# A change to a kernel

A Trainium2 kernel in raw Bass. Each change is traced through the code before it is run; then its result is given, and at the end why.

## The inputs

From the reference program:

~~~python
kernel_name = 'mk_xattn_ffn_d1_seqx_r8_f685d3'
~~~

The reference program's inputs, by name, type and shape:

~~~text
x: float32 [4, 256, 256]
ctx_512: float32 [4, 256, 64]
L0_xattn_Wq: float32 [64, 64]
L0_xattn_Wk: float32 [64, 64]
L0_xattn_gamma_raw: float32 []
L0_ffn_gate_w: float32 [8, 256]
L0_ffn_w1: float32 [8, 128, 256]
L0_ffn_w2: float32 [8, 256, 128]
L0_ffn_w3: float32 [8, 128, 256]
L0_ffn_ws1: float32 [128, 256]
L0_ffn_ws2: float32 [256, 128]
L0_ffn_ws3: float32 [128, 256]
~~~

## The kernel

This version passes the check below. Parts that the changes do not touch are left out, as marked.

~~~python
import concourse.bass as bass
from concourse import mybir
from contextlib import ExitStack
F32 = mybir.dt.float32
F32R = mybir.dt.float32r
ALU = mybir.AluOpType
ACT = mybir.ActivationFunctionType
P = 128
B = 4
N = 256
D = 256
DC = 64
HEADS = 4
T = N // P
KD = D // P
E = 8
INTER = 128
TOPK = int(N * 0.3)
SIM_SCALE = 1.0 / (float(DC // HEADS) ** 0.5 * HEADS)
LOWEST = -3.0e38
ROUNDS = (TOPK + 7) // 8
KTH = (TOPK - 1) % 8
WINDOW = 24
AIM = TOPK - WINDOW // 2 - 1
FIRST_PIVOT = 0.6
DENSITY = 118.0
FILL = 6
SLOTS = 1 + E // 2
def experts_of(slot):
    return [0] if slot == 0 else [2 * slot - 1, 2 * slot]
def attention_ffn(nc, x, ctxT, wqkT, gamma, gateT, w1t, w3t, w2t, ws1t, ws3t, ws2t, out):
    es = ExitStack()
    with es:
        def sb(name, shape, dt=F32):
            return es.enter_context(nc.sbuf_tensor(name, shape, dt))
        def pb(name):
            return es.enter_context(nc.psum_tensor(name, [P, 512], F32))
        def sem(name):
            return es.enter_context(nc.semaphore(name))
# ... lines 40 to 116 left out
        prod = sb("prod", [P, 512])
        gc = [sb(f"gc{i}", [P, 512]) for i in range(2)]
# ... lines 119 to 125 left out
        ps_c = pb("ps_c")
# ... lines 127 to 140 left out
        above_ready = sem("above_ready")
        gamma_tanh = sem("gamma_tanh")
        gamma_ready = sem("gamma_ready")
        gate_hi = sem("gate_hi")
        gate_ready = sem("gate_ready")
        w_hi = sem("w_hi")
        w_lo0 = sem("w_lo0")
        w_lo = sem("w_lo")
        qk_ready = sem("qk_ready")
        qk_copied = sem("qk_copied")
        sim_ready = sem("sim_ready")
        sim_copied = sem("sim_copied")
        tanh_ready = sem("tanh_ready")
        sig_ready = sem("sig_ready")
        stats0_ready = sem("stats0_ready")
# ... lines 156 to 172 left out
        zhi_ready = sem("zhi_ready")
        zlo_ready = sem("zlo_ready")
        logits_ready = sem("logits_ready")
        lgd_ready = sem("lgd_ready")
# ... lines 177 to 179 left out
        combT_copied = sem("combT_copied")
# ... lines 181 to 183 left out
        prod_ready = sem("prod_ready")
        spread_ready = sem("spread_ready")
        gc_ready = sem("gc_ready")
        ghi_ready = sem("ghi_ready")
        glo_ready = sem("glo_ready")
# ... lines 189 to 194 left out
        def _(sp):
            sp.dma_start(wqk_sb[:, :, :], wqkT).then_inc(ctx0_in, 16)
            sp.dma_start(ctx_sb[:, 0:N], ctxT[:, 0:N]).then_inc(ctx0_in, 16)
            sp.dma_start(x_sb[:, 0, :, :], x[0].rearrange("(t p) d -> p t d", p=P)).then_inc(x_in[0], 16)
            sp.dma_start(up_raw[:, 0, 0, :, :], ws1t).then_inc(w_in[0], 16)
            sp.dma_start(up_raw[:, 0, 1, :, :], ws3t).then_inc(w_in[0], 16)
            sp.dma_start(dn_raw[:, 0, :], ws2t).then_inc(w_in[0], 16)
            for s in range(1, SLOTS):
                e = 2 * s - 2
                sp.dma_start(up_raw[:, 1 + e:3 + e, 0, :, :], w1t[:, e:e + 2, :, :]).then_inc(w_in[s], 16)
                sp.dma_start(up_raw[:, 1 + e:3 + e, 1, :, :], w3t[:, e:e + 2, :, :]).then_inc(w_in[s], 16)
                sp.dma_start(dn_raw[:, 1 + e:3 + e, :], w2t[:, e:e + 2, :]).then_inc(w_in[s], 16)
                if s == 1:
                    sp.dma_start(ctx_sb[:, N:], ctxT[:, N:]).then_inc(ctx_in, 16)
            for b in range(1, B):
                sp.dma_start(x_sb[:, b, :, :], x[b].rearrange("(t p) d -> p t d", p=P)).then_inc(x_in[b], 16)
            for b in range(B):
                sp.wait_ge(fin_ready, b + 1)
                sp.dma_start(out[b].rearrange("(t p) d -> p t d", p=P), fin[b][:, :, :]).then_inc(out_done, 16)
            sp.wait_ge(out_done, 16 * B)
        @block.gpsimd
        def _(pool):
            done = [0]
            def link(ins):
                done[0] += 1
                ins.then_inc(pool_self, 1)
                pool.wait_ge(pool_self, done[0])
            def lower_parts(s):
                a, z_ = 2 * s - 1, 2 * s + 1
                pool.wait_ge(w_hi, 2 * s + 1)
                nc.gpsimd.tensor_tensor(up_lo[:, a:z_], up_raw[:, a:z_], up_hi[:, a:z_].bitcast(F32),
                                        ALU.subtract).then_inc(w_lo, 1)
                pool.wait_ge(w_hi, 2 * s + 2)
                nc.gpsimd.tensor_tensor(dn_lo[:, a:z_], dn_raw[:, a:z_], dn_hi[:, a:z_].bitcast(F32),
                                        ALU.subtract).then_inc(w_lo, 1)
            def norm1(b):
                pool.wait_ge(stats1_ready, b + 1)
                link(nc.gpsimd.tensor_scalar(var1[:, :], mv1[:, :, 1], 1e-5, None, ALU.add))
                link(nc.gpsimd.tensor_tensor(rs1[:, :], var1[:, :], minus_half[:, :], ALU.pow))
                if b == 0:
                    pool.wait_ge(gamma_ready, 1)
                link(nc.gpsimd.tensor_scalar(c1[:, :], rs1[:, :], g_rest[:, 0:1], None, ALU.mult))
                nc.gpsimd.tensor_scalar(sc1[:, :], c1[:, :], 1.0, None, ALU.add)
                link(nc.gpsimd.tensor_tensor(mc1[:, :], mv1[:, :, 0], c1[:, :], ALU.mult))
                link(nc.gpsimd.tensor_scalar(bi1[:, :], mc1[:, :], -1.0, None, ALU.mult))
                for t in range(T):
                    last = nc.gpsimd.tensor_scalar(ln1[:, t, :], x_sb[:, b, t, :], sc1[:, t:t + 1],
                                                   bi1[:, t:t + 1], ALU.mult, ALU.add)
                last.then_inc(norm1_done, 1)
            def deviation(b):
                pool.wait_ge(stats0_ready, b + 1)
                link(nc.gpsimd.tensor_tensor(dev[:, :], mv0[:, :, 1], plus_half[:, :], ALU.pow))
                nc.gpsimd.tensor_scalar(step[:, :], dev[:, :], 1.0 / DENSITY, None, ALU.mult).then_inc(step_ready, 1)
            def sigmoid(b):
                pool.wait_ge(tanh_ready, b + 1)
                nc.gpsimd.tensor_scalar(sig[b % 2][:, :, :], sig[b % 2][:, :, :], g_quarter[:, 0:1], g_quarter[:, 0:1],
                                        ALU.mult, ALU.add).then_inc(sig_ready, 1)
            def add_masked(b):
                pool.wait_ge(norm1_done, b + 1)
                pool.wait_ge(masked_ready, T * (b + 1))
                nc.gpsimd.tensor_tensor(base[:, :, :], ln1[:, :, :], masked[:, :, :],
                                        ALU.add).then_inc(base_ready, 1)
            def norm2(b):
                pool.wait_ge(stats2_ready, b + 1)
                link(nc.gpsimd.tensor_scalar(var2[:, :], mv2[:, :, 1], 1e-5, None, ALU.add))
                nc.gpsimd.tensor_tensor(rs2[:, :], var2[:, :], minus_half[:, :], ALU.pow).then_inc(rs2_ready, 1)
            def exps(b):
                pool.wait_ge(lgd_ready, b + 1)
                nc.gpsimd.tensor_tensor(ex[:, :, :], euler[:, :, :], lgd[:, :, :], ALU.pow).then_inc(exp_ready, 1)
            def low_g(b, s):
                i = SLOTS * b + s
                w = N * len(experts_of(s))
                pool.wait_ge(ghi_ready, i + 1)
                nc.gpsimd.tensor_tensor(g_lo[i % 3][:, :w], gc[i % 2][:, :w], g_hi[i % 3][:, :w].bitcast(F32),
                                        ALU.subtract).then_inc(glo_ready, 1)
            nc.gpsimd.memset(plus_half[:, :], 0.5)
            nc.gpsimd.memset(minus_half[:, :], -0.5)
# ... lines 272 to 286 left out
                if half == 0:
                    link(last)
            last.then_inc(pick_ready, 1)
            deviation(0)
            norm1(0)
            sigmoid(0)
            lower_parts(1)
            add_masked(0)
            deviation(1)
            norm2(0)
            sigmoid(1)
            norm1(1)
            exps(0)
            lower_parts(2)
            for b in range(B):
                low_g(b, 0)
                if b == 0:
                    lower_parts(3)
                low_g(b, 1)
                if b + 1 < B:
                    add_masked(b + 1)
                if b == 0:
                    lower_parts(4)
                low_g(b, 2)
                if b + 1 < B:
                    norm2(b + 1)
                if b + 2 < B:
                    deviation(b + 2)
                low_g(b, 3)
                if b + 2 < B:
                    sigmoid(b + 2)
                if b + 1 < B:
                    exps(b + 1)
                    low_g(b, 4)
                if b + 2 < B:
                    norm1(b + 2)
        @block.scalar
        def _(act):
            nc.scalar.preload_act_table(ACT.Silu)
            act.dma_start(gamma_sb[:, :], gamma.partition_broadcast(P)).then_inc(gamma_in, 16)
            act.dma_start(gate_sb[:, :, :], gateT).then_inc(gate_in, 16)
            def upper_parts(s):
                ps = experts_of(s)
                a, z_ = ps[0], ps[-1] + 1
                act.wait_ge(w_in[s], 48)
                nc.scalar.activation(up_hi[:, a:z_], up_raw[:, a:z_], ACT.Copy).then_inc(w_hi, 1)
                nc.scalar.activation(dn_hi[:, a:z_], dn_raw[:, a:z_], ACT.Copy).then_inc(w_hi, 1)
            def copy_qk(b):
                act.wait_ge(qk_ready, b + 1)
                for a in range(2):
                    nc.scalar.activation(qkT[:, a, :], ps_b[a * DC:(a + 1) * DC, 0:N], ACT.Copy)\
                        .then_inc(qk_copied, 1)
            def copy_scores(b):
                v = ps_b[:, :].rearrange("p (t n) -> p t n", t=T)
                if b >= 2:
                    act.wait_ge(masked_ready, T * (b - 1))
                for t in range(T):
                    act.wait_ge(sim_ready, b + 1)
                    nc.scalar.activation(scores[b % 2][:, t, :], v[:, t, :], ACT.Copy).then_inc(sim_copied, 1)
                nc.scalar.activation(sig[b % 2][:, :, :], v, ACT.Tanh, scale=SIM_SCALE / 2).then_inc(tanh_ready, 1)
            def high_z(b):
                act.wait_ge(zT_ready, b + 1)
                if b >= 2:
                    act.wait_ge(u_ready, SLOTS * (b - 1))
                nc.scalar.activation(z_hi[b % 2][:, :, :], ps_b[:, :].rearrange("p (k n) -> p k n", k=KD),
                                     ACT.Copy).then_inc(zhi_ready, 1)
            def copy_logits(b):
                act.wait_ge(lgT_ready, b + 1)
                nc.scalar.activation(lgT[:, :], ps_a[0:2 * E, 0:N], ACT.Copy).then_inc(lgT_copied, 1)
            def copy_combT(b):
                act.wait_ge(combT_ready, b + 1)
                if b >= 1:
                    act.wait_ge(spread_ready, 4 * b)
                nc.scalar.activation(combT[:, :], ps_a[0:2 * E, 0:N], ACT.Copy).then_inc(combT_copied, 1)
            def silu(b, s):
                i = SLOTS * b + s
                w = N * len(experts_of(s))
                act.wait_ge(h_ready, i + 1)
                if i >= 2:
                    act.wait_ge(prod_ready, i - 1)
                nc.scalar.activation(sil[i % 2][:, :w], ps_h[i % 2][:, :w], ACT.Silu).then_inc(silu_ready, 1)
            def high_g(b, s):
                i = SLOTS * b + s
                w = N * len(experts_of(s))
                if s == 0:
                    act.wait_ge(prod_ready, i + 1)
                else:
                    act.wait_ge(gc_ready, 4 * b + s)
                if i >= 3:
                    act.wait_ge(down_done, i - 2)
                nc.scalar.activation(g_hi[i % 3][:, :w], gc[i % 2][:, :w], ACT.Copy).then_inc(ghi_ready, 1)
            copy_qk(0)
            copy_scores(0)
# ... lines 380 to 383 left out
            upper_parts(1)
            copy_scores(1)
            act.wait_ge(gate_in, 16)
            nc.scalar.activation(gate_r[:, :, 0, :], gate_sb[:, :, :], ACT.Copy).then_inc(gate_hi, 1)
            upper_parts(2)
            act.wait_ge(pick_ready, 1)
            nc.scalar.activation(pick_r[:, :, :], pick[:, :, :], ACT.Copy).then_inc(pick_rounded, 1)
            upper_parts(3)
            upper_parts(4)
            high_z(0)
            copy_logits(0)
            for b in range(B):
                silu(b, 0)
                high_g(b, 0)
                if b + 2 < B:
                    copy_qk(b + 2)
                silu(b, 1)
                copy_combT(b)
                high_g(b, 1)
                if b + 2 < B:
                    copy_scores(b + 2)
                silu(b, 2)
                high_g(b, 2)
                silu(b, 3)
                if b + 1 < B:
                    high_z(b + 1)
                high_g(b, 3)
                if b + 1 < B:
                    copy_logits(b + 1)
                silu(b, 4)
                high_g(b, 4)
        @block.vector
        def _(dve):
            done = [0]
            near_mark = [0] * T
            def link(ins):
                done[0] += 1
                ins.then_inc(dve_self, 1)
                dve.wait_ge(dve_self, done[0])
            def stats(src, st, mv, ready):
                for t in range(T):
                    last = nc.vector.bn_stats(st[:, t, :], src[:, t, :])
                link(last)
                for t in range(T):
                    last = nc.vector.bn_aggr(mv[:, t, :], st[:, t, :])
                last.then_inc(ready, 1)
            def norm1(b):
                dve.wait_ge(x_in[b], 16)
                if b >= 1:
                    dve.wait_ge(norm1_done, b)
                stats(x_sb[:, b], st1, mv1, stats1_ready)
            def above_pivot(b, n):
                for t in range(T):
                    last = nc.vector.tensor_scalar(over[:, t, :], scores[b % 2][:, t, :], pivot[n][:, t:t + 1], 0.0,
                                                   ALU.is_gt, ALU.add, accum_out=count[:, t:t + 1])
                return last
            def score_stats(b):
                for t in range(T):
                    dve.wait_ge(sim_copied, T * b + t + 1)
                    last = nc.vector.bn_stats(st0[:, t, :], scores[b % 2][:, t, :])
                link(last)
                for t in range(T):
                    last = nc.vector.bn_aggr(mv0[:, t, :], st0[:, t, :])
                last.then_inc(stats0_ready, 1)
            def find_pivot(b):
                dve.wait_ge(stats0_ready, b + 1)
                dve.wait_ge(step_ready, b + 1)
                link(nc.vector.scalar_tensor_tensor(pivot[0][:, :], dev[:, :], FIRST_PIVOT, mv0[:, :, 0],
                                                    ALU.mult, ALU.add))
                link(above_pivot(b, 0))
                link(nc.vector.scalar_tensor_tensor(delta[:, :], count[:, :], float(AIM), step[:, :],
                                                    ALU.subtract, ALU.mult))
                link(nc.vector.tensor_tensor(pivot[1][:, :], pivot[0][:, :], delta[:, :], ALU.add))
            def drop_above(b):
                link(above_pivot(b, 1))
                link(nc.vector.scalar_tensor_tensor(left[:, :, :], over[:, :, :], LOWEST, scores[b % 2][:, :, :],
                                                    ALU.mult, ALU.add))
            def take_near(b, r):
                for t in range(T):
                    if r > 0:
                        dve.wait_ge(dve_self, near_mark[t])
                        nc.vector.match_replace(out=left[:, t, :], in_to_replace=near[:, t, 8 * r - 8:8 * r],
                                                in_values=left[:, t, :], imm_value=LOWEST).then_inc(dve_self, 1)
                        done[0] += 1
                        near_mark[t] = done[0]
                for t in range(T):
                    if r > 0:
                        dve.wait_ge(dve_self, near_mark[t])
                    nc.vector.max(near[:, t, 8 * r:8 * r + 8], left[:, t, :]).then_inc(dve_self, 1)
                    done[0] += 1
                    near_mark[t] = done[0]
            def pick_kth(b):
                dve.wait_ge(dve_self, near_mark[T - 1])
                dve.wait_ge(above_ready, 1)
                link(nc.vector.tensor_tensor(place[:, :, :], above[:, :, :],
                                             count[:, :].unsqueeze(2).broadcast_to([P, T, WINDOW]), ALU.is_equal))
                if b >= 1:
                    dve.wait_ge(hits_ready, b)
                nc.vector.tensor_reduce(hit[:, :], place[:, :, :], axis=mybir.AxisListType.XY, op=ALU.add)\
                    .then_inc(hit_ready, 1)
                last = nc.vector.tensor_tensor(kth_pick[:, :, :], near[:, :, :], place[:, :, :], ALU.mult)
                link(last)
                link(nc.vector.tensor_reduce(kth[:, :], kth_pick[:, :, :], axis=mybir.AxisListType.X, op=ALU.add))
            def check_hits(b):
                dve.wait_ge(hits_ready, b + 1)
                link(nc.vector.tensor_copy(hits[:, :], ps_a[0:1, 0:1]))
                all_hits = dve.value_load(hits[0:1, 0:1], min_val=0, max_val=N)
                with dve.If(all_hits < N):
                    n = 0
                    for r in range(ROUNDS):
                        src = scores[b % 2] if r == 0 else left
                        for t in range(T):
                            if r > 0:
                                dve.wait_ge(fallback[b], n - 1)
                            nc.vector.max(top8[:, t, :], src[:, t, :]).then_inc(fallback[b], 1)
                            n += 1
                        if r == ROUNDS - 1:
                            break
                        for t in range(T):
                            dve.wait_ge(fallback[b], n - 1)
                            nc.vector.match_replace(out=left[:, t, :], in_to_replace=top8[:, t, :],
                                                    in_values=src[:, t, :], imm_value=LOWEST)\
                                .then_inc(fallback[b], 1)
                            n += 1
                    dve.wait_ge(fallback[b], n)
                    nc.vector.tensor_copy(kth[:, :], top8[:, :, KTH]).then_inc(fallback[b], 1)
                    dve.wait_ge(fallback[b], n + 1)
            def mask(b):
                dve.wait_ge(sig_ready, b + 1)
                for t in range(T):
                    nc.vector.scalar_tensor_tensor(masked[:, t, :], scores[b % 2][:, t, :], kth[:, t:t + 1],
                                                   sig[b % 2][:, t, :], ALU.is_ge, ALU.mult).then_inc(masked_ready, 1)
            def lower_parts0():
                dve.wait_ge(w_hi, 1)
                nc.vector.tensor_tensor(up_lo[:, 0], up_raw[:, 0], up_hi[:, 0].bitcast(F32),
                                        ALU.subtract).then_inc(w_lo0, 1)
                dve.wait_ge(w_hi, 2)
                nc.vector.tensor_tensor(dn_lo[:, 0], dn_raw[:, 0], dn_hi[:, 0].bitcast(F32),
                                        ALU.subtract).then_inc(w_lo0, 1)
            def residual1(b):
                dve.wait_ge(maskT_ready, b + 1)
                dve.wait_ge(base_ready, b + 1)
                if b >= 2:
                    dve.wait_ge(fin_ready, b - 1)
                nc.vector.tensor_tensor(x1[b % 2][:, :, :], base[:, :, :],
                                        ps_a[:, :].rearrange("p (t n) -> p t n", t=T), ALU.add).then_inc(x1_ready, 1)
                dve.wait_ge(x1_ready, b + 1)
                stats(x1[b % 2], st2, mv2, stats2_ready)
            def norm2(b):
                dve.wait_ge(rs2_ready, b + 1)
                dve.wait_ge(stats2_ready, b + 1)
                for t in range(T):
                    nc.vector.tensor_scalar(z[:, t, :], x1[b % 2][:, t, :], mv2[:, t, 0:1], rs2[:, t:t + 1],
                                            ALU.subtract, ALU.mult).then_inc(z_ready, 1)
            def low_z(b):
                dve.wait_ge(zhi_ready, b + 1)
                nc.vector.tensor_tensor(z_lo[b % 2][:, :, :], ps_b[:, :].rearrange("p (k n) -> p k n", k=KD),
                                        z_hi[b % 2][:, :, :].bitcast(F32), ALU.subtract).then_inc(zlo_ready, 1)
            def route_a(b):
                dve.wait_ge(logits_ready, b + 1)
                link(nc.vector.tensor_copy(lgp[:, :, :, :],
                                           ps_a[:, 0:T * 2 * E].rearrange("p (t a e) -> p t a e", t=T, a=2)))
                link(nc.vector.tensor_tensor(lgx[:, :, 0:E], lgp[:, :, 0, :], lgp[:, :, 1, :], ALU.add))
                for t in range(T):
                    last = nc.vector.max(lg8[:, t, :], lgx[:, t, 0:E])
                link(last)
                nc.vector.tensor_copy(take[:, :, 0:2], lg8[:, :, 0:2]).then_inc(dve_self, 1)
                done[0] += 1
                if b >= 1:
                    dve.wait_ge(exp_ready, b)
                nc.vector.tensor_tensor(lgd[:, :, :], lgx[:, :, 0:E], lg8[:, :, 0:1].broadcast_to([P, T, E]),
                                        ALU.subtract).then_inc(lgd_ready, 1)
                dve.wait_ge(dve_self, done[0])
                for t in range(T):
                    last = nc.vector.match_replace(out=rest[:, t, :], in_to_replace=take[:, t, :],
                                                   in_values=lgx[:, t, :], imm_value=LOWEST)
                link(last)
                link(nc.vector.tensor_tensor(chosen[:, :, :], lgx[:, :, 0:E], rest[:, :, 0:E], ALU.not_equal))
            def route_b(b):
                dve.wait_ge(exp_ready, b + 1)
                nc.vector.tensor_reduce(exs[:, :], ex[:, :, :], axis=mybir.AxisListType.X, op=ALU.add)\
                    .then_inc(dve_self, 1)
                done[0] += 1
                nc.vector.tensor_tensor(exc[:, :, :], ex[:, :, :], chosen[:, :, :], ALU.mult)
                dve.wait_ge(dve_self, done[0])
                link(nc.vector.reciprocal(exr[:, :], exs[:, :]))
                link(nc.vector.tensor_tensor(comb[:, :, :], exc[:, :, :],
                                             exr[:, :].unsqueeze(2).broadcast_to([P, T, E]), ALU.mult))
                link(nc.vector.tensor_copy(comb_r[:, :, 0, :], comb[:, :, :]))
                nc.vector.tensor_tensor(comb_r[:, :, 1, :], comb[:, :, :], comb_r[:, :, 0, :].bitcast(F32),
                                        ALU.subtract).then_inc(comb_ready, 1)
            def gate_values(b, s):
                i = SLOTS * b + s
                w = N * len(experts_of(s))
                dve.wait_ge(silu_ready, i + 1)
                dve.wait_ge(u_ready, i + 1)
                if i >= 2:
                    dve.wait_ge(glo_ready, i - 1)
                if s == 0:
                    nc.vector.tensor_tensor(gc[i % 2][:, :w], sil[i % 2][:, :w], ps_u[i % 2][:, :w],
                                            ALU.mult).then_inc(prod_ready, 1)
                else:
                    nc.vector.tensor_tensor(prod[:, :w], sil[i % 2][:, :w], ps_u[i % 2][:, :w],
                                            ALU.mult).then_inc(prod_ready, 1)
                    dve.wait_ge(prod_ready, i + 1)
                    dve.wait_ge(spread_ready, 4 * b + s)
                    nc.vector.tensor_tensor(gc[i % 2][:, :w], prod[:, :w], ps_c[:, :w],
                                            ALU.mult).then_inc(gc_ready, 1)
            def low_g(b, s):
                i = SLOTS * b + s
                dve.wait_ge(gc_ready, 4 * b + s)
                dve.wait_ge(ghi_ready, i + 1)
                nc.vector.tensor_tensor(g_lo[i % 3][:, :], gc[i % 2][:, :], g_hi[i % 3][:, :].bitcast(F32),
                                        ALU.subtract).then_inc(glo_last, 1)
            def residual2(b):
                dve.wait_ge(down_done, SLOTS * (b + 1))
                nc.vector.tensor_tensor(fin[b][:, :, :], x1[b % 2][:, :, :],
                                        ps_y[:, :].rearrange("p (t d) -> p t d", t=T), ALU.add).then_inc(fin_ready, 1)
            norm1(0)
            score_stats(0)
            dve.wait_ge(gamma_tanh, 1)
            nc.vector.tensor_scalar(g_rest[:, :], g_tanh[:, :], -0.5, 0.5, ALU.mult, ALU.add)
            nc.vector.tensor_scalar(g_quarter[:, :], g_tanh[:, :], 0.125, 0.125, ALU.mult, ALU.add)\
                .then_inc(gamma_ready, 1)
            find_pivot(0)
            drop_above(0)
            for r in range(WINDOW // 8):
                take_near(0, r)
            pick_kth(0)
            check_hits(0)
            mask(0)
            score_stats(1)
            dve.wait_ge(gate_hi, 1)
            nc.vector.tensor_tensor(gate_r[:, :, 1, :], gate_sb[:, :, :], gate_r[:, :, 0, :].bitcast(F32),
                                    ALU.subtract).then_inc(gate_ready, 1)
            residual1(0)
            lower_parts0()
            norm2(0)
            norm1(1)
            find_pivot(1)
            low_z(0)
            drop_above(1)
            dve.wait_ge(consts_ready, 1)
            route_a(0)
            take_near(1, 0)
            gate_values(0, 0)
            route_b(0)
            take_near(1, 1)
            take_near(1, 2)
            pick_kth(1)
            for b in range(B):
                if b >= 1:
                    gate_values(b, 0)
                    route_b(b)
                gate_values(b, 1)
                if b >= 1:
                    residual2(b - 1)
                if b + 1 < B:
                    check_hits(b + 1)
                    mask(b + 1)
                gate_values(b, 2)
                if b + 1 < B:
                    residual1(b + 1)
                if b + 2 < B:
                    score_stats(b + 2)
                if b + 1 < B:
                    norm2(b + 1)
                if b + 2 < B:
                    find_pivot(b + 2)
                gate_values(b, 3)
                if b + 2 < B:
                    drop_above(b + 2)
                if b + 1 < B:
                    low_z(b + 1)
                if b + 2 < B:
                    take_near(b + 2, 0)
                if b + 1 < B:
                    route_a(b + 1)
                if b + 2 < B:
                    take_near(b + 2, 1)
                gate_values(b, 4)
                if b + 2 < B:
                    take_near(b + 2, 2)
                    pick_kth(b + 2)
                    norm1(b + 2)
            low_g(B - 1, SLOTS - 1)
            residual2(B - 1)
        @block.tensor
        def _(pe):
            def project(b):
                if b == 0:
                    pe.wait_ge(ctx0_in, 32)
                else:
                    pe.wait_ge(ctx_in, 16)
                    pe.wait_ge(tanh_ready, b)
                    if b >= 2:
                        pe.wait_ge(zlo_ready, b - 1)
                nc.tensor.matmul(ps_b[:, 0:N], wqk_sb[:, :, :].rearrange("p a c -> p (a c)"),
                                 ctx_sb[:, b * N:(b + 1) * N], start=True, stop=True).then_inc(qk_ready, 1)
            def similar(b):
                pe.wait_ge(qk_copied, 2 * b + 2)
                for t in range(T):
                    last = nc.tensor.matmul(ps_b[:, t * N:(t + 1) * N], qkT[:, 0, t * P:(t + 1) * P], qkT[:, 1, :],
                                            start=True, stop=True)
                last.then_inc(sim_ready, 1)
            def sum_hits(b):
                if b >= 1:
                    pe.wait_ge(combT_copied, b)
                pe.wait_ge(ident_ready, 2)
                pe.wait_ge(above_ready, 1)
                pe.wait_ge(hit_ready, b + 1)
                nc.tensor.matmul(ps_a[0:1, 0:1], ones[:, :], hit[:, :], start=True, stop=True).then_inc(hits_ready, 1)
            def transpose_masked(b):
                for t in range(T):
                    pe.wait_ge(masked_ready, T * b + t + 1)
                    for j in range(T):
                        last = nc.tensor.transpose(ps_a[:, j * N + t * P:j * N + (t + 1) * P],
                                                   masked[:, t, j * P:(j + 1) * P], ident[:, :])
                last.then_inc(maskT_ready, 1)
            def transpose_z(b):
                pe.wait_ge(tanh_ready, min(b + 2, B))
                for t in range(T):
                    pe.wait_ge(z_ready, T * b + t + 1)
                    for k in range(KD):
                        last = nc.tensor.transpose(ps_b[:, k * N + t * P:k * N + (t + 1) * P],
                                                   z[:, t, k * P:(k + 1) * P], ident[:, :])
                last.then_inc(zT_ready, 1)
            def logits(b):
                pe.wait_ge(zhi_ready, b + 1)
                if b == 0:
                    pe.wait_ge(gate_ready, 1)
                pe.wait_ge(zlo_ready, b + 1)
                pe.wait_ge(x1_ready, b + 1)
                n = 0
                for zz in (z_hi, z_lo):
                    for k in range(KD):
                        last = nc.tensor.matmul(ps_a[0:2 * E, 0:N], gate_r[:, k, :, :].rearrange("p a e -> p (a e)"),
                                                zz[b % 2][:, k, :], start=(n == 0), stop=(n == 2 * KD - 1))
                        n += 1
                last.then_inc(lgT_ready, 1)
            def transpose_logits(b):
                pe.wait_ge(lgT_copied, b + 1)
                for t in range(T):
                    last = nc.tensor.transpose(ps_a[:, t * 2 * E:(t + 1) * 2 * E], lgT[:, t * P:(t + 1) * P],
                                               ident[0:2 * E, 0:2 * E])
                last.then_inc(logits_ready, 1)
            def transpose_comb(b):
                pe.wait_ge(comb_ready, b + 1)
                for t in range(T):
                    last = nc.tensor.transpose(ps_a[0:2 * E, t * P:(t + 1) * P],
                                               comb_r[:, t, :, :].rearrange("p a e -> p (a e)").bitcast(F32),
                                               ident[:, :])
                last.then_inc(combT_ready, 1)
            def up(b, s):
                i = SLOTS * b + s
                if b == 0:
                    pe.wait_ge(w_hi, 2 * s + 2)
                    if s == 0:
                        pe.wait_ge(w_lo0, 2)
                    else:
                        pe.wait_ge(w_lo, 2 * s)
                if i >= 2:
                    pe.wait_ge(silu_ready, i - 1)
                    pe.wait_ge(prod_ready, i - 1)
                for a, (bank, ready) in enumerate(((ps_h, h_ready), (ps_u, u_ready))):
                    for n, e in enumerate(experts_of(s)):
                        dst = bank[i % 2][:, n * N:(n + 1) * N]
                        m = 0
                        for w, zz in ((up_hi, z_hi), (up_lo, z_hi), (up_hi, z_lo)):
                            if zz is z_lo:
                                pe.wait_ge(zlo_ready, b + 1)
                            for k in range(KD):
                                last = nc.tensor.matmul(dst, w[:, e, a, k, :], zz[b % 2][:, k, :],
                                                        start=(m == 0), stop=(m == 3 * KD - 1))
                                m += 1
                    last.then_inc(ready, 1)
            def spread(b, s):
                if s == 1:
                    pe.wait_ge(combT_copied, b + 1)
                if b == 0 and s == 1:
                    pe.wait_ge(pick_rounded, 1)
                if b > 0 or s > 1:
                    pe.wait_ge(gc_ready, 4 * b + s - 1)
                for n in range(2):
                    last = nc.tensor.matmul(ps_c[:, n * N:(n + 1) * N], pick_r[:, 2 * s - 2 + n, :], combT[:, :],
                                            start=True, stop=True)
                last.then_inc(spread_ready, 1)
            def down(b, s):
                i = SLOTS * b + s
                if s == 0 and b >= 1:
                    pe.wait_ge(fin_ready, b)
                pe.wait_ge(ghi_ready, i + 1)
                if i == SLOTS * B - 1:
                    pe.wait_ge(glo_last, 1)
                else:
                    pe.wait_ge(glo_ready, i + 1)
                for n, e in enumerate(experts_of(s)):
                    for t in range(T):
                        tok = slice(n * N + t * P, n * N + (t + 1) * P)
                        for m, (g, w) in enumerate(((g_hi, dn_hi), (g_hi, dn_lo), (g_lo, dn_hi))):
                            last = nc.tensor.matmul(ps_y[:, t * D:(t + 1) * D], g[i % 3][:, tok], w[:, e, :],
                                                    start=(s == 0 and t == 0 and m == 0),
                                                    stop=(s == SLOTS - 1 and n == 1 and m == 2),
                                                    skip_group_check=True)
                last.then_inc(down_done, 1)
            project(0)
            similar(0)
            project(1)
            similar(1)
            sum_hits(0)
            transpose_masked(0)
            transpose_z(0)
            logits(0)
            transpose_logits(0)
            for b in range(B):
                up(b, 0)
                if b >= 1:
                    down(b - 1, 3)
                if b + 2 < B:
                    project(b + 2)
                up(b, 1)
                transpose_comb(b)
                if b >= 1:
                    down(b - 1, 4)
                if b + 1 < B:
                    sum_hits(b + 1)
                spread(b, 1)
                if b + 2 < B:
                    similar(b + 2)
                up(b, 2)
                if b + 1 < B:
                    transpose_masked(b + 1)
                down(b, 0)
                spread(b, 2)
                up(b, 3)
                if b + 1 < B:
                    transpose_z(b + 1)
                down(b, 1)
                spread(b, 3)
                if b + 1 < B:
                    logits(b + 1)
                down(b, 2)
                if b + 1 < B:
                    transpose_logits(b + 1)
                up(b, 4)
                spread(b, 4)
            down(B - 1, 3)
            down(B - 1, 4)
def kernel(**inputs):
    import numpy as np
    import concourse.bacc as bacc
    from concourse.bass_utils import run_bass_kernel_spmd
    f = {k: np.asarray(v) for k, v in inputs.items()}
    def up_layout(w):
        e = w.shape[0]
        return w.transpose(2, 0, 1).reshape(KD, P, e, INTER).transpose(1, 2, 0, 3)
# ... lines 840 to 854 left out
    args = [nc.dram_tensor(k, v.shape, mybir.dt.from_np(v.dtype), kind="ExternalInput").ap()
            for k, v in arrays.items()]
    args.append(nc.dram_tensor("out_x", (B, N, D), F32, kind="ExternalOutput").ap())
# ... lines 858 to 861 left out
~~~

## The check

Each version is built for the chip and then run in the instruction-level simulator with its race detector on. The run must end, and the outputs must be finite and agree with the reference within bounds. A version can fail by a data race, a semaphore race, a deadlock, NaN or inf, wrong values, a read of memory that it has not written, or a refusal by the build. The simulator fills memory that was never written with NaN and refuses most reads of bytes that still belong to an earlier tile.

## Change 1, to the kernel above

~~~diff
--- before.py
+++ after.py
@@ -144,8 +144,10 @@
         gate_hi = sem("gate_hi")
         gate_ready = sem("gate_ready")
         w_hi = sem("w_hi")
-        w_lo0 = sem("w_lo0")
-        w_lo = sem("w_lo")
+        up_lo0_ready = sem("up_lo0_ready")
+        dn_lo0_ready = sem("dn_lo0_ready")
+        up_lo_ready = sem("up_lo_ready")
+        dn_lo_ready = sem("dn_lo_ready")
         qk_ready = sem("qk_ready")
         qk_copied = sem("qk_copied")
         sim_ready = sem("sim_ready")
@@ -219,14 +221,16 @@
                 done[0] += 1
                 ins.then_inc(pool_self, 1)
                 pool.wait_ge(pool_self, done[0])
-            def lower_parts(s):
+            def lower_up(s):
                 a, z_ = 2 * s - 1, 2 * s + 1
                 pool.wait_ge(w_hi, 2 * s + 1)
                 nc.gpsimd.tensor_tensor(up_lo[:, a:z_], up_raw[:, a:z_], up_hi[:, a:z_].bitcast(F32),
-                                        ALU.subtract).then_inc(w_lo, 1)
+                                        ALU.subtract).then_inc(up_lo_ready, 1)
+            def lower_down(s):
+                a, z_ = 2 * s - 1, 2 * s + 1
                 pool.wait_ge(w_hi, 2 * s + 2)
                 nc.gpsimd.tensor_tensor(dn_lo[:, a:z_], dn_raw[:, a:z_], dn_hi[:, a:z_].bitcast(F32),
-                                        ALU.subtract).then_inc(w_lo, 1)
+                                        ALU.subtract).then_inc(dn_lo_ready, 1)
             def norm1(b):
                 pool.wait_ge(stats1_ready, b + 1)
                 link(nc.gpsimd.tensor_scalar(var1[:, :], mv1[:, :, 1], 1e-5, None, ALU.add))
@@ -290,36 +294,40 @@
             deviation(0)
             norm1(0)
             sigmoid(0)
-            lower_parts(1)
+            lower_up(1)
+            lower_up(2)
             add_masked(0)
             deviation(1)
             norm2(0)
             sigmoid(1)
+            lower_down(1)
+            lower_up(3)
+            lower_up(4)
+            exps(0)
+            low_g(0, 0)
+            lower_down(2)
             norm1(1)
-            exps(0)
-            lower_parts(2)
+            lower_down(3)
+            lower_down(4)
             for b in range(B):
-                low_g(b, 0)
-                if b == 0:
-                    lower_parts(3)
-                low_g(b, 1)
+                if b >= 1:
+                    low_g(b - 1, 4)
+                    low_g(b, 0)
                 if b + 1 < B:
                     add_masked(b + 1)
-                if b == 0:
-                    lower_parts(4)
-                low_g(b, 2)
-                if b + 1 < B:
-                    norm2(b + 1)
                 if b + 2 < B:
                     deviation(b + 2)
+                low_g(b, 1)
+                if b + 2 < B:
+                    sigmoid(b + 2)
+                if b + 1 < B:
+                    norm2(b + 1)
+                low_g(b, 2)
                 low_g(b, 3)
                 if b + 2 < B:
-                    sigmoid(b + 2)
+                    norm1(b + 2)
                 if b + 1 < B:
                     exps(b + 1)
-                    low_g(b, 4)
-                if b + 2 < B:
-                    norm1(b + 2)
         @block.scalar
         def _(act):
             nc.scalar.preload_act_table(ACT.Silu)
@@ -388,20 +396,23 @@
             upper_parts(2)
             act.wait_ge(pick_ready, 1)
             nc.scalar.activation(pick_r[:, :, :], pick[:, :, :], ACT.Copy).then_inc(pick_rounded, 1)
+            copy_qk(2)
             upper_parts(3)
+            copy_scores(2)
             upper_parts(4)
             high_z(0)
+            silu(0, 0)
             copy_logits(0)
+            high_g(0, 0)
+            silu(0, 1)
             for b in range(B):
-                silu(b, 0)
-                high_g(b, 0)
-                if b + 2 < B:
-                    copy_qk(b + 2)
-                silu(b, 1)
+                if b >= 1:
+                    high_g(b - 1, 4)
+                    silu(b, 0)
+                    high_g(b, 0)
+                    silu(b, 1)
                 copy_combT(b)
                 high_g(b, 1)
-                if b + 2 < B:
-                    copy_scores(b + 2)
                 silu(b, 2)
                 high_g(b, 2)
                 silu(b, 3)
@@ -410,8 +421,12 @@
                 high_g(b, 3)
                 if b + 1 < B:
                     copy_logits(b + 1)
+                if b + 3 < B:
+                    copy_qk(b + 3)
                 silu(b, 4)
-                high_g(b, 4)
+                if b + 3 < B:
+                    copy_scores(b + 3)
+            high_g(B - 1, 4)
         @block.vector
         def _(dve):
             done = [0]
@@ -445,17 +460,18 @@
                 for t in range(T):
                     last = nc.vector.bn_aggr(mv0[:, t, :], st0[:, t, :])
                 last.then_inc(stats0_ready, 1)
-            def find_pivot(b):
+            def first_pivot(b):
                 dve.wait_ge(stats0_ready, b + 1)
                 dve.wait_ge(step_ready, b + 1)
                 link(nc.vector.scalar_tensor_tensor(pivot[0][:, :], dev[:, :], FIRST_PIVOT, mv0[:, :, 0],
                                                     ALU.mult, ALU.add))
                 link(above_pivot(b, 0))
+            def second_pivot(b):
                 link(nc.vector.scalar_tensor_tensor(delta[:, :], count[:, :], float(AIM), step[:, :],
                                                     ALU.subtract, ALU.mult))
                 link(nc.vector.tensor_tensor(pivot[1][:, :], pivot[0][:, :], delta[:, :], ALU.add))
+                link(above_pivot(b, 1))
             def drop_above(b):
-                link(above_pivot(b, 1))
                 link(nc.vector.scalar_tensor_tensor(left[:, :, :], over[:, :, :], LOWEST, scores[b % 2][:, :, :],
                                                     ALU.mult, ALU.add))
             def take_near(b, r):
@@ -513,13 +529,14 @@
                 for t in range(T):
                     nc.vector.scalar_tensor_tensor(masked[:, t, :], scores[b % 2][:, t, :], kth[:, t:t + 1],
                                                    sig[b % 2][:, t, :], ALU.is_ge, ALU.mult).then_inc(masked_ready, 1)
-            def lower_parts0():
+            def lower_up0():
                 dve.wait_ge(w_hi, 1)
                 nc.vector.tensor_tensor(up_lo[:, 0], up_raw[:, 0], up_hi[:, 0].bitcast(F32),
-                                        ALU.subtract).then_inc(w_lo0, 1)
+                                        ALU.subtract).then_inc(up_lo0_ready, 1)
+            def lower_down0():
                 dve.wait_ge(w_hi, 2)
                 nc.vector.tensor_tensor(dn_lo[:, 0], dn_raw[:, 0], dn_hi[:, 0].bitcast(F32),
-                                        ALU.subtract).then_inc(w_lo0, 1)
+                                        ALU.subtract).then_inc(dn_lo0_ready, 1)
             def residual1(b):
                 dve.wait_ge(maskT_ready, b + 1)
                 dve.wait_ge(base_ready, b + 1)
@@ -577,18 +594,21 @@
                 w = N * len(experts_of(s))
                 dve.wait_ge(silu_ready, i + 1)
                 dve.wait_ge(u_ready, i + 1)
-                if i >= 2:
-                    dve.wait_ge(glo_ready, i - 1)
                 if s == 0:
+                    if i >= 2:
+                        dve.wait_ge(glo_ready, i - 1)
                     nc.vector.tensor_tensor(gc[i % 2][:, :w], sil[i % 2][:, :w], ps_u[i % 2][:, :w],
                                             ALU.mult).then_inc(prod_ready, 1)
                 else:
                     nc.vector.tensor_tensor(prod[:, :w], sil[i % 2][:, :w], ps_u[i % 2][:, :w],
                                             ALU.mult).then_inc(prod_ready, 1)
-                    dve.wait_ge(prod_ready, i + 1)
-                    dve.wait_ge(spread_ready, 4 * b + s)
-                    nc.vector.tensor_tensor(gc[i % 2][:, :w], prod[:, :w], ps_c[:, :w],
-                                            ALU.mult).then_inc(gc_ready, 1)
+            def weigh_values(b, s):
+                i = SLOTS * b + s
+                if i >= 2:
+                    dve.wait_ge(glo_ready, i - 1)
+                dve.wait_ge(prod_ready, i + 1)
+                dve.wait_ge(spread_ready, 4 * b + s)
+                nc.vector.tensor_tensor(gc[i % 2][:, :], prod[:, :], ps_c[:, :], ALU.mult).then_inc(gc_ready, 1)
             def low_g(b, s):
                 i = SLOTS * b + s
                 dve.wait_ge(gc_ready, 4 * b + s)
@@ -605,7 +625,9 @@
             nc.vector.tensor_scalar(g_rest[:, :], g_tanh[:, :], -0.5, 0.5, ALU.mult, ALU.add)
             nc.vector.tensor_scalar(g_quarter[:, :], g_tanh[:, :], 0.125, 0.125, ALU.mult, ALU.add)\
                 .then_inc(gamma_ready, 1)
-            find_pivot(0)
+            lower_up0()
+            first_pivot(0)
+            second_pivot(0)
             drop_above(0)
             for r in range(WINDOW // 8):
                 take_near(0, r)
@@ -617,55 +639,59 @@
             nc.vector.tensor_tensor(gate_r[:, :, 1, :], gate_sb[:, :, :], gate_r[:, :, 0, :].bitcast(F32),
                                     ALU.subtract).then_inc(gate_ready, 1)
             residual1(0)
-            lower_parts0()
+            first_pivot(1)
             norm2(0)
-            norm1(1)
-            find_pivot(1)
+            second_pivot(1)
             low_z(0)
             drop_above(1)
+            take_near(1, 0)
+            gate_values(0, 0)
             dve.wait_ge(consts_ready, 1)
             route_a(0)
-            take_near(1, 0)
-            gate_values(0, 0)
+            gate_values(0, 1)
+            take_near(1, 1)
+            lower_down0()
             route_b(0)
-            take_near(1, 1)
             take_near(1, 2)
+            weigh_values(0, 1)
             pick_kth(1)
+            norm1(1)
             for b in range(B):
+                if b + 1 < B:
+                    check_hits(b + 1)
+                    mask(b + 1)
                 if b >= 1:
                     gate_values(b, 0)
                     route_b(b)
-                gate_values(b, 1)
-                if b >= 1:
+                    gate_values(b, 1)
                     residual2(b - 1)
-                if b + 1 < B:
-                    check_hits(b + 1)
-                    mask(b + 1)
+                    weigh_values(b, 1)
+                if b + 2 < B:
+                    score_stats(b + 2)
+                    norm1(b + 2)
+                    first_pivot(b + 2)
                 gate_values(b, 2)
+                weigh_values(b, 2)
                 if b + 1 < B:
                     residual1(b + 1)
                 if b + 2 < B:
-                    score_stats(b + 2)
+                    second_pivot(b + 2)
                 if b + 1 < B:
                     norm2(b + 1)
-                if b + 2 < B:
-                    find_pivot(b + 2)
                 gate_values(b, 3)
+                weigh_values(b, 3)
+                if b + 1 < B:
+                    low_z(b + 1)
                 if b + 2 < B:
                     drop_above(b + 2)
-                if b + 1 < B:
-                    low_z(b + 1)
-                if b + 2 < B:
                     take_near(b + 2, 0)
-                if b + 1 < B:
-                    route_a(b + 1)
-                if b + 2 < B:
                     take_near(b + 2, 1)
-                gate_values(b, 4)
-                if b + 2 < B:
                     take_near(b + 2, 2)
                     pick_kth(b + 2)
-                    norm1(b + 2)
+                if b + 1 < B:
+                    route_a(b + 1)
+                gate_values(b, 4)
+                weigh_values(b, 4)
             low_g(B - 1, SLOTS - 1)
             residual2(B - 1)
         @block.tensor
@@ -676,7 +702,7 @@
                 else:
                     pe.wait_ge(ctx_in, 16)
                     pe.wait_ge(tanh_ready, b)
-                    if b >= 2:
+                    if b >= 3:
                         pe.wait_ge(zlo_ready, b - 1)
                 nc.tensor.matmul(ps_b[:, 0:N], wqk_sb[:, :, :].rearrange("p a c -> p (a c)"),
                                  ctx_sb[:, b * N:(b + 1) * N], start=True, stop=True).then_inc(qk_ready, 1)
@@ -687,8 +713,10 @@
                                             start=True, stop=True)
                 last.then_inc(sim_ready, 1)
             def sum_hits(b):
-                if b >= 1:
-                    pe.wait_ge(combT_copied, b)
+                if b == 1:
+                    pe.wait_ge(combT_copied, 1)
+                elif b >= 2:
+                    pe.wait_ge(lgd_ready, b)
                 pe.wait_ge(ident_ready, 2)
                 pe.wait_ge(above_ready, 1)
                 pe.wait_ge(hit_ready, b + 1)
@@ -701,7 +729,7 @@
                                                    masked[:, t, j * P:(j + 1) * P], ident[:, :])
                 last.then_inc(maskT_ready, 1)
             def transpose_z(b):
-                pe.wait_ge(tanh_ready, min(b + 2, B))
+                pe.wait_ge(tanh_ready, max(3, min(b + 2, B)))
                 for t in range(T):
                     pe.wait_ge(z_ready, T * b + t + 1)
                     for k in range(KD):
@@ -736,12 +764,14 @@
                 last.then_inc(combT_ready, 1)
             def up(b, s):
                 i = SLOTS * b + s
+                if s == 0:
+                    pe.wait_ge(zhi_ready, b + 1)
                 if b == 0:
                     pe.wait_ge(w_hi, 2 * s + 2)
                     if s == 0:
-                        pe.wait_ge(w_lo0, 2)
+                        pe.wait_ge(up_lo0_ready, 1)
                     else:
-                        pe.wait_ge(w_lo, 2 * s)
+                        pe.wait_ge(up_lo_ready, s)
                 if i >= 2:
                     pe.wait_ge(silu_ready, i - 1)
                     pe.wait_ge(prod_ready, i - 1)
@@ -772,6 +802,10 @@
                 i = SLOTS * b + s
                 if s == 0 and b >= 1:
                     pe.wait_ge(fin_ready, b)
+                if b == 0 and s == 0:
+                    pe.wait_ge(dn_lo0_ready, 1)
+                elif b == 0:
+                    pe.wait_ge(dn_lo_ready, s)
                 pe.wait_ge(ghi_ready, i + 1)
                 if i == SLOTS * B - 1:
                     pe.wait_ge(glo_last, 1)
@@ -786,48 +820,53 @@
                                                     stop=(s == SLOTS - 1 and n == 1 and m == 2),
                                                     skip_group_check=True)
                 last.then_inc(down_done, 1)
-            project(0)
-            similar(0)
-            project(1)
-            similar(1)
+            for b in range(3):
+                project(b)
+                similar(b)
             sum_hits(0)
             transpose_masked(0)
             transpose_z(0)
+            up(0, 0)
             logits(0)
+            up(0, 1)
             transpose_logits(0)
+            up(0, 2)
+            down(0, 0)
+            transpose_comb(0)
+            spread(0, 1)
+            sum_hits(1)
             for b in range(B):
-                up(b, 0)
                 if b >= 1:
-                    down(b - 1, 3)
-                if b + 2 < B:
-                    project(b + 2)
-                up(b, 1)
-                transpose_comb(b)
+                    up(b, 0)
+                    up(b, 1)
+                    down(b - 1, 4)
+                    transpose_comb(b)
+                    spread(b, 1)
+                    up(b, 2)
+                if b + 1 < B:
+                    transpose_masked(b + 1)
                 if b >= 1:
-                    down(b - 1, 4)
-                if b + 1 < B:
-                    sum_hits(b + 1)
-                spread(b, 1)
-                if b + 2 < B:
-                    similar(b + 2)
-                up(b, 2)
-                if b + 1 < B:
-                    transpose_masked(b + 1)
-                down(b, 0)
+                    down(b, 0)
                 spread(b, 2)
                 up(b, 3)
                 if b + 1 < B:
                     transpose_z(b + 1)
                 down(b, 1)
                 spread(b, 3)
+                down(b, 2)
                 if b + 1 < B:
                     logits(b + 1)
-                down(b, 2)
+                if b + 3 < B:
+                    project(b + 3)
+                up(b, 4)
                 if b + 1 < B:
                     transpose_logits(b + 1)
-                up(b, 4)
                 spread(b, 4)
-            down(B - 1, 3)
+                if b + 3 < B:
+                    similar(b + 3)
+                down(b, 3)
+                if b + 2 < B:
+                    sum_hits(b + 2)
             down(B - 1, 4)
 def kernel(**inputs):
     import numpy as np
~~~

### Trace

1. The diff in order:
   - Semaphores: `w_lo0`, `w_lo` become `up_lo0_ready`, `dn_lo0_ready`, `up_lo_ready`, `dn_lo_ready`.
   - Pool: `lower_parts` is split and the queue reordered; `low_g(b,4)` goes to the next trip.
   - ACT: `copy_qk(2)` and `copy_scores(2)` move before `high_z(0)`, batch 3's copies into trip 0, `high_g(b,4)` to the next trip.
   - DVE: the pivot search, `lower_parts0` and `gate_values` are split; `prod` now lives longer; the order changes.
   - PE: waits in `project`, `sum_hits`, `transpose_z`, `up` and `down` change. `ps_a` and `ps_b` see a new order.

2. New semaphores. `up(0,s)` waits `up_lo_ready >= s`. Pool issues `lower_up` 1, 2, 3, 4, one increment each, so s means parts 1..s. `down(0,s)` waits `dn_lo_ready >= s`; `lower_down` also runs 1, 2, 3, 4. Slot 0 has its own pair, incremented by DVE only. `dn_hi` is covered by `w_hi >= 2s+2` in `up(0,s)`, which precedes `down(0,s)` on PE. No old name remains in the printed lines.

3. `ps_b` at the start. PE runs project/similar 0, 1, 2. `project(2)` waits `tanh_ready >= 2`, so ACT has read scores 1. `zlo_ready` is dropped for b=2; is a z tile still in the bank? `transpose_z(0)` comes later on PE, so none exists. `transpose_z(0)` waits `max(3, min(2,4)) = 3`, so batch 2's scores have been read.

4. `ps_b` later. `transpose_z(1)` overwrites z 0: `up(0,0)` on PE already waited `zlo_ready >= 1`, and `low_z` itself waits `zhi_ready`. `project(3)` waits `tanh_ready >= 3` and `zlo_ready >= 2`, so both reads of z 1 are over. `similar(3)` waits `qk_copied >= 8`. `transpose_z(2)` waits tanh 4. `transpose_z(3)` follows `up(2,0)`, which waited zlo 3. All uses are ordered.

5. `scores` and `sig` slot 0. `copy_scores(2)` waits `masked_ready >= 2`, which the second instruction of `mask(0)` raises after all DVE reads of batch 0. Can this deadlock? `mask(0)` needs `hits_ready` 1, and `sum_hits(0)` now sits behind `similar(2)`. That needs `copy_qk(2)`, which ACT issues before `copy_scores(2)`. `copy_qk(2)` needs `project(2)`, so tanh 2, and `copy_scores(1)` has no masked wait. `mask(0)` also needs `sigmoid(0)`, still ahead of the `lower_up` calls on Pool. The chain ends. ACT lines 380 to 383 are partly left out; the uses of `w_hi` and `qk_ready` need only DMAs and early PE work. `copy_scores(3)` waits masked 4, given by `mask(1)`.

6. `ps_a`. `sum_hits(1)` waits `combT_copied >= 1`. `sum_hits(2)`, at the end of trip 0, follows `transpose_logits(1)` and waits `lgd_ready >= 2`. Is route_a's PSUM read over by then? `link(nc.vector.tensor_copy(lgp...` completes before the `lgd` instruction, so yes. `sum_hits(3)` waits lgd 3, likewise.

7. Is the hit count destroyed before `check_hits(2)` reads it? The next PE write to `ps_a` is `transpose_comb(1)`, waiting `comb_ready >= 2`. DVE trip 1 runs `check_hits(2)`, whose copy is linked, then `mask(2)`, then `route_b(1)`. The read is first. `transpose_masked(2)` then follows `spread(1,1)`, which waited `combT_copied >= 2`, so ACT's read is over. `logits(b)` waits `x1_ready`. Batch 3 has the same order.

8. `prod` and `gc`. `gate_values(0,1)` writes `prod`; `weigh_values(0,1)` reads it before `gate_values(0,2)`; every later pair keeps that order, including `gate_values(1,1)`, `residual2(0)`, `weigh_values(1,1)`. For s of 1 or more w is 512, so full slices match. `gc[i%2]` is rewritten after `glo_ready >= i-1`, meaning `low_g` of i-2, which itself follows `high_g`. At i=5 the wait is 4, met by `low_g(0,3)`. Pool keeps 0, 1, 2, ..., 18, and DVE does 19. `gate_values` for s>0 no longer waits glo but does not touch `gc`.

9. `g_hi`/`g_lo` slots: `high_g(i)` waits `down_done >= i-2`. i=6 needs 4 (`down(0,3)`, end of PE trip 0); i=7 needs 5 (`down(0,4)`, after `up(1,1)`); i=8 needs 6 (`down(1,0)`, before `up(1,3)`). No cycle.

10. Split pivot. Between `first_pivot(b)` and `second_pivot(b)` nothing writes `count`, `delta`, `step` or `pivot`; Pool's next `deviation` waits a later `stats0_ready`. `above_pivot(b,1)` is linked, and `over` and `count` stay untouched until `drop_above` and `pick_kth`. Does the fallback spoil `left`? `check_hits(b+1)` runs at the top of a trip, before `drop_above(b+2)` and after the previous `pick_kth`. `kth` is used by `mask(b+1)` before `pick_kth(b+2)` rewrites it.

11. Prelude liveness. DVE `weigh_values(0,1)` needs `spread(0,1)`, behind `down(0,0)`: ghi 1, glo 1, `dn_lo0_ready` 1. `lower_down0` precedes it on DVE. Pool reaches `low_g(0,0)` after `exps(0)`, whose lgd comes from `route_a(0)`. `transpose_comb(0)` needs `route_b(0)`, also earlier. `up(0,2)` needs silu 1, prod 1. Pool's `norm1(1)` needs stats1 2, issued by DVE after `pick_kth(1)`; nothing DVE waits on before that lies behind it. `pick_kth(1)` needs hits 1.

12. Trip 0. `add_masked(1)` needs `mask(1)`, which needs `sum_hits(1)`, placed before the loop. `first_pivot(2)` needs `deviation(2)`, right after `add_masked(1)`. DVE `norm1(2)` needs `norm1_done` 2, from before Pool's loop. `norm2(1)` on Pool follows `low_g(0,1)` and `sigmoid(2)`, with ghi 2 and tanh 3 available. `low_z(1)` needs `high_z(1)`, after `silu(0,3)`. `pick_kth(2)` needs hits 2. `copy_qk(3)` needs `project(3)`, before `up(0,4)`; `copy_scores(3)` needs `similar(3)`, behind `spread(0,4)` with gc 3. All advance.

13. Trip 1 and the end. `residual2(0)` precedes `weigh_values(1,1)` and needs `down(0,4)`: ghi 5 from `high_g(0,4)` at ACT's trip top, glo 5 from Pool's trip top after `exps(1)`, whose lgd is earlier. `down(1,0)` waits fin 1. `residual1(2)` waits fin 1 for `x1[0]`, already given. In trip 3 `down(3,3)` needs glo 19, and `down(3,4)` needs `glo_last`; ACT's final `high_g(3,4)` supplies ghi 20.

14. Single buffers. `masked` is rewritten by `mask(b+1)` after `residual1(b)` waited maskT and base. `base` is rewritten after `masked_ready`, later than `residual1`. `mv1` is guarded by `norm1_done`. `comb_r` of batch 1 is written after `spread_ready` showed `transpose_comb(0)` done. `up(b,0)` now waits `zhi_ready`, needed because `up(0,0)` precedes `logits(0)`; `z_hi` reuse keeps `u_ready`.

15. Weighing: no fault was found. The riskiest new access is `sum_hits(2)` into `ps_a` with `transpose_comb(1)` behind it, closed by `pe.wait_ge(lgd_ready, b)` and by `comb_ready` following `check_hits(2)` on DVE. The forecast is a pass, the remaining doubt being a missed cycle in the long reordering.

Verdict before the run: it passes the check (chance of passing: 90 in 100).

### Result

The version passed the check.

## Why change 1 passed

A near version read memory that it had not written, or went out of bounds:

~~~text
RuntimeError: Attempt to read data for sbuf tensor z_hi0 (id: 69) accessed memory that's uninitialized
~~~

From that version to this one:

~~~diff
--- before.py
+++ after.py
@@ -765,4 +765,6 @@
             def up(b, s):
                 i = SLOTS * b + s
+                if s == 0:
+                    pe.wait_ge(zhi_ready, b + 1)
                 if b == 0:
                     pe.wait_ge(w_hi, 2 * s + 2)
~~~

The place most easily broken is the first read of `z_hi`. In the passing kernel `logits(0)` ran before `up(0, 0)` on the tensor queue, and its `pe.wait_ge(zhi_ready, b + 1)` also protected the later `up(0, 0)`.

Change 1 moves `up(0, 0)` ahead of `logits(0)`. The other waits that `up(0, 0)` meets concern weights: `w_hi` and `up_lo0_ready`. The inner `zlo_ready` wait comes only when `zz is z_lo`, after the two groups of matmuls that read `z_hi`. `transpose_z(0)` stands just before on the same queue, but it only produces what `high_z(0)` on ACT must still copy into `z_hi[0]`.

The added `if s == 0: pe.wait_ge(zhi_ready, b + 1)` closes this: it asks for 1 at b=0, which only the completed `high_z(0)` gives.

The near version differs in exactly those two lines, and its message names `z_hi0` as uninitialized, so its reader is `up(0, 0)`: the other readers of `z_hi`, `logits` and `low_z`, wait for `zhi_ready` themselves. For b of 1 or more, `logits(b)` still runs in the preceding trip and gives the same order.

The deciding rule comes from the code and the message: a consumer on another engine needs a wait on the producer's completion. No chip run of either version is shown.

The trace in hindsight. The forecast was right. Step 14 holds the deciding fact: the wait is "needed because `up(0,0)` precedes `logits(0)`". It gets one sentence there, while step 15 ranks `sum_hits(2)` as the riskiest access. Steps 5 and 11 lean on the unseen ACT lines between `copy_scores(0)` and `upper_parts(1)`, where slot 0's `w_hi` increments must stand. The pass settles, in the simulator, the doubt in step 15 about "a missed cycle in the long reordering". It says nothing of a run on the chip.

To carry over. When a consumer is moved ahead of another instruction group on its queue, list the waits that group made on its behalf, here `zhi_ready` in `logits(0)`, and check that each is now made before the consumer's first read.
